# A change to a kernel

A Trainium2 kernel in Tile for eight cores. Each change is traced through the code before it is run; then its result is given, and at the end why.

## The inputs

From the reference program:

~~~python
kernel_name = 'mk_prb_d1_jaxref_r4_e2b38f'
~~~

The reference program's inputs, by name, type and shape, before any split over the cores:

~~~text
L0_attn_hidden_states: bfloat16 [2, 4096, 512]
L0_attn_Wq: bfloat16 [512, 512]
L0_attn_Wk: bfloat16 [512, 512]
L0_attn_Wv: bfloat16 [512, 512]
L0_attn_Wb: bfloat16 [512, 16]
L0_attn_o_norm_weight: bfloat16 [32]
L0_attn_Wo: bfloat16 [512, 512]
L0_ffn_gate_w: bfloat16 [512, 1536]
L0_ffn_up_w: bfloat16 [512, 1536]
L0_ffn_down_w: bfloat16 [1536, 512]
L0_ffn_gate_scale: bfloat16 [1536]
L0_ffn_up_scale: bfloat16 [1536]
L0_ffn_down_scale: bfloat16 [512]
~~~

## The kernel

This version passes the check below. Parts that the changes do not touch are left out, as marked.

~~~python
from itertools import islice
from concourse import mybir
import concourse.bass as bass
from concourse.masks import make_identity
from concourse.kernels.custom_comms.mesh import tile_mesh_allgather_device
from concourse.kernels.custom_comms.operand import get_peer_info
from concourse.libnrt import PhysicalAddress, logical_to_physical_core_id
BF = mybir.dt.bfloat16
F32 = mybir.dt.float32
I32 = mybir.dt.int32
I16 = mybir.dt.int16
ALU = mybir.AluOpType
ACTF = mybir.ActivationFunctionType
AX = mybir.AxisListType
MESH = ("core_a", "core_b", "hbm")
GROUPS = [list(range(8))]
def input_shard_spec():
    return {
        "L0_attn_hidden_states": (None, MESH, None),
        "L0_ffn_gate_w": (None, MESH),
        "L0_ffn_up_w": (None, MESH),
        "L0_ffn_down_w": (None, MESH),
        "L0_ffn_down_scale": (MESH,),
    }
def bc(ap, axis, n):
    a = ap.unsqueeze(axis)
    shape = list(a.shape)
    shape[axis] = n
    return a.to_broadcast(shape)
def rsqrt(nc, pool, x, n, tag):
    v = nc.vector
    y = pool.tile([128, n], F32, name=f"{tag}_y", tag="rs_y", bufs=2)
    t = pool.tile([128, n], F32, name=f"{tag}_t", tag="rs_t", bufs=1)
    h = pool.tile([128, n], F32, name=f"{tag}_h", tag="rs_h", bufs=1)
    v.tensor_single_scalar(out=t[:].bitcast(I32), in_=x[:].bitcast(I32), scalar=1, op=ALU.logical_shift_right)
    v.tensor_scalar(out=y[:].bitcast(I32), in0=t[:].bitcast(I32), scalar1=-1.0, scalar2=float(0x5F3759DF), op0=ALU.mult, op1=ALU.add)
    v.tensor_scalar(out=h[:], in0=x[:], scalar1=-0.5, scalar2=None, op0=ALU.mult)
    for _ in range(2):
        v.tensor_tensor(out=t[:], in0=y[:], in1=y[:], op=ALU.mult)
        v.tensor_tensor(out=t[:], in0=t[:], in1=h[:], op=ALU.mult)
        v.scalar_tensor_tensor(out=y[:], in0=t[:], scalar=1.5, in1=y[:], op0=ALU.add, op1=ALU.mult)
    return y
def kernel(tc, ins, outs):
# ... lines 44 to 47 left out
    PE = nc.tensor
    E = mybir.EngineType
    Q = [slice(32 * q, 32 * q + 32) for q in range(4)]
    H = [slice(0, 64), slice(64, 128)]
    ds_d = nc.dram_tensor("ffn_ds", [98304], BF)
    df_d = nc.dram_tensor("ffn_df", [8 * 98304], BF)
    land = [nc.dram_tensor(f"land{t}", [8, 128, 512], BF) for t in range(8)]
# ... lines 55 to 58 left out
    ppb = tc.psum_pool(name="ppb", bufs=2)
    pps = tc.psum_pool(name="pps", bufs=3)
    with const as const, sm as sm, work as work, big as big, ppb as ppb, pps as pps:
        def t4(name):
            return big.tile([128, 2048], BF, name=name, tag="t4", bufs=9)
        def nt(name):
            return big.tile([128, 4096], BF, name=name, tag="nt", bufs=4)
        def w1(name):
            return work.tile([128, 1024], BF, name=name, tag="w1", bufs=5)
        def psum2(name):
            return pps.tile([128, 2, 512], F32, name=name, tag="ps")
        turn = [0]
        def evac(out, in_):
            turn[0] += 1
            if turn[0] % 5 in (2, 4):
                nc.vector.tensor_copy(out, in_)
            else:
                nc.scalar.copy(out, in_)
        xe = nt("xe")
        xs = [xe[:, t * 512:t * 512 + 512] for t in range(8)]
        Wkq = nt("wkq")
        Wv_ = t4("wv")
        W = {"k": Wkq[:, 0:2048], "q": Wkq[:, 2048:4096], "v": Wv_[:]}
        wb = const.tile([128, 4, 16], BF, name="wb")
        def load_w(nm):
            nc.sync.dma_start(out=W[nm].rearrange("p (k n) -> p k n", k=4),
                              in_=ins["L0_attn_W" + nm].rearrange("(k p) n -> p k n", p=128))
# ... lines 86 to 93 left out
        fuse0 = const.tile([128, 12, 512], BF, name="fuse0")
        gsh, ush, dsh = (fuse0[:, 4 * i:4 * i + 4].rearrange("p a b -> p (a b)") for i in range(3))
        dsc = sm.tile([128, 64], BF, name="dsc", bufs=1)
        warm = const.tile([128, 512], BF, name="warm")
        nc.vector.memset(warm[:], 0.0)
        nc.scalar.activation(warm[:, 0:1], warm[:, 0:1], ACTF.Silu)
        wps = ppb.tile([128, 512], F32, name="wps", tag="pb")
        for i in range(16):
            PE.matmul(wps[:], warm[:, 0:128], warm[:], start=True, stop=True)
        ident = const.tile([128, 128], BF, name="ident")
        make_identity(nc, ident[:])
        i32t = const.tile([128, 32], BF, name="i32t")
        i64t = const.tile([128, 64], BF, name="i64t")
        mlow = const.tile([128, 64], BF, name="mlow")
        mupp = const.tile([128, 64], BF, name="mupp")
        minc = const.tile([128, 64], BF, name="minc")
        for t, val, cmp, step, mult in ((mlow, -1.0, ALU.is_gt, -1, 1), (mupp, -1.0, ALU.is_gt, 1, -1), (minc, 1.0, ALU.is_ge, 1, -1)):
# ... lines 111 to 114 left out
        with nc.allow_non_contiguous_dma(reason="column shards"):
            nc.gpsimd.dma_start(out=gsh[:, 0:768].rearrange("p (k n) -> p k n", k=4),
                                in_=ins["L0_ffn_gate_w"].rearrange("(k p) n -> p k n", p=128))
            nc.gpsimd.dma_start(out=ush[:, 0:768].rearrange("p (k n) -> p k n", k=4),
                                in_=ins["L0_ffn_up_w"].rearrange("(k p) n -> p k n", p=128))
            nc.gpsimd.dma_start(out=dsh[:, 0:768].rearrange("p (k n) -> p k n", k=12),
                                in_=ins["L0_ffn_down_w"].rearrange("(k p) n -> p k n", p=128))
            nc.gpsimd.dma_start(out=dsc[:], in_=ins["L0_ffn_down_scale"][:].partition_broadcast(128))
        ind = const.tile([128, 4], BF, name="ind")
        ind32 = const.tile([128, 4], BF, name="ind32")
# ... lines 125 to 129 left out
        xnT = const.tile([128, 4, 8, 128], BF, name="xnT")
        def norm(b):
            mv = sm.tile([128, 4, 2], F32, name="mv")
            for t in range(4):
                st = sm.tile([128, 6], F32, name="st")
                nc.vector.bn_stats(out=st[:], in_=xs[b * 4 + t])
                nc.vector.bn_aggr(out=mv[:, t, :], in_=st[:])
            ve = sm.tile([128, 4], F32, name="ve")
            nc.vector.tensor_scalar(out=ve[:], in0=mv[:, :, 1], scalar1=1e-5, scalar2=None, op0=ALU.add)
            rstd = rsqrt(nc, sm, ve, 4, "ln")
            for t2 in range(2):
                ps = pps.tile([128, 2, 1024], BF, name="pT", tag="ps")
                for j in range(2):
                    t = t2 * 2 + j
                    xn = w1("xn")
                    nc.vector.tensor_scalar(out=xn[:, 0:512], in0=xs[b * 4 + t], scalar1=mv[:, t, 0:1], scalar2=rstd[:, t:t + 1],
                                            op0=ALU.subtract, op1=ALU.mult)
                    for k in range(4):
                        PE.transpose(ps[:, j, k * 128:k * 128 + 128], xn[:, k * 128:k * 128 + 128], ident[:])
                    cp = nc.scalar.copy if j else nc.vector.tensor_copy
                    cp(xnT[:, :, b * 4 + t, :], ps[:, j, 0:512].rearrange("p (k n) -> p k n", k=4))
                yield
        wg = const.tile([128, 4, 1536], BF, name="wg")
        wu = const.tile([128, 4, 1536], BF, name="wu")
        wo = const.tile([128, 4, 512], BF, name="wo")
        onw = const.tile([128, 1], BF, name="onw")
        onwf = const.tile([128, 1], F32, name="onwf")
        wd = const.tile([128, 8, 12, 64], BF, name="wd")
        gsc = const.tile([128, 12], BF, name="gsc")
        usc = const.tile([128, 12], BF, name="usc")
        gscf = const.tile([128, 12], F32, name="gscf")
        uscf = const.tile([128, 12], F32, name="uscf")
        def weights():
            for sh in (gsh, ush, dsh):
                qm = t4("qm")
                src, e, m = sh[:, 0:768], sh[:, 1024:1792], qm[:].bitcast(F32)[:, 0:768]
                nc.vector.tensor_single_scalar(out=e.bitcast(I16), in_=src.bitcast(I16), scalar=0x7F80, op=ALU.bitwise_and)
                nc.vector.tensor_scalar(out=m, in0=e, scalar1=2.0 ** -6, scalar2=1.5 * 2.0 ** 20, op0=ALU.max, op1=ALU.mult)
                qs_ = t4("qsum")
                s = qs_[:].bitcast(F32)[:, 0:768]
                nc.gpsimd.tensor_tensor(out=s, in0=m, in1=src, op=ALU.add)
                nc.gpsimd.tensor_tensor(out=src, in0=s, in1=m, op=ALU.subtract)
            dv = dsh[:, 0:768].rearrange("p (k n) -> p k n", k=12)
            nc.gpsimd.tensor_tensor(out=dv, in0=dv, in1=bc(dsc[:], 1, 12), op=ALU.mult)
            nc.gpsimd.dma_start(out=ds_d[:].rearrange("(p f) -> p f", p=128), in_=dsh[:, 0:768])
            wg5 = wg[:].rearrange("p k (r n) -> p k r n", r=8)
            wu5 = wu[:].rearrange("p k (r n) -> p k r n", r=8)
            with tc.collective(replica_groups=GROUPS, shared_outs=[wg[:], wu[:], df_d[:]], sems=3) as cc:
                for sem, dst, full, sh, pat in ((cc.sems[0], wg5, wg[:], gsh[:, 0:768].rearrange("p (k n) -> p k n", k=4), "R p k n -> S p k R n"),
                                                (cc.sems[1], wu5, wu[:], ush[:, 0:768].rearrange("p (k n) -> p k n", k=4), "R p k n -> S p k R n"),
                                                (cc.sems[2], df_d[:], df_d[:], ds_d[:], "R c -> S (R c)")):
                    inc = cc.remote_dma_broadcast_einops(dst, sh, remote_sem=sem, repeat=pat)
                    cc.wait_inc(sem, inc, acquire=[full])
            nc.sync.dma_start(out=wo[:], in_=ins["L0_attn_Wo"].rearrange("(k p) n -> p k n", p=128))
            for q in range(4):
                nc.sync.dma_start(out=onw[Q[q], :], in_=ins["L0_attn_o_norm_weight"][:].unsqueeze(1))
            nc.sync.dma_start(out=wd[:], in_=df_d[:].rearrange("(r p k n) -> p r k n", r=8, p=128, k=12))
            with nc.allow_non_contiguous_dma(reason="per-channel scales"):
                nc.sync.dma_start(out=gsc[:], in_=ins["L0_ffn_gate_scale"].rearrange("(m p) -> p m", p=128))
                nc.sync.dma_start(out=usc[:], in_=ins["L0_ffn_up_scale"].rearrange("(m p) -> p m", p=128))
            nc.gpsimd.tensor_copy(gscf[:], gsc[:])
            nc.gpsimd.tensor_copy(uscf[:], usc[:])
            nc.gpsimd.tensor_copy(onwf[:], onw[:])
            nc.vector.tensor_scalar(out=wo[:], in0=wo[:], scalar1=onwf[:], scalar2=None, op0=ALU.mult)
        FU = [[fuse0[:, m] for m in range(12)], []]
        def ffn_gate_up(m, b):
            pg = ppb.tile([128, 512], F32, name="pg", tag="pb")
            for k in range(4):
                PE.matmul(pg[:], wg[:, k, m * 128:m * 128 + 128], xnT[:, k, b * 4:b * 4 + 4, :], start=k == 0, stop=k == 3)
            sg = work.tile([128, 512], BF, name="sg", bufs=2)
            nc.scalar.activation(sg[:], pg[:], ACTF.Silu, scale=gscf[:, m:m + 1])
            yield
            pu = ppb.tile([128, 512], F32, name="pu", tag="pb")
# ... lines 203 to 207 left out
        send = const.tile([128, 2, 4, 64], BF, name="send")
        ST = [{}, {}]
        qe = const.tile([128, 128], F32, name="qeps")
        def proj(b):
            S = ST[b]
            KQ = big.tile([128, 4, 4, 2, 128], BF, name="KQ", tag="kq", bufs=2)
            K4 = big.tile([128, 4, 16, 32], BF, name="K4", tag="k4", bufs=2)
            X = [big.tile([128, 2, 16, 96], BF, name="X", tag="x6", bufs=4) for _ in range(2)]
            S.update(KQ=KQ, K4=K4, X=X)
            ZE = big.tile([128, 9, 4, 64], BF, name="ZE", tag="ZE", bufs=2)
            S["ZE"] = ZE
            nc.gpsimd.memset(ZE[:, 1:9, :, 0:32], 0.0)
            nc.gpsimd.memset(ZE[:, 0, :, 32:64], 0.0)
            nc.gpsimd.tensor_copy(ZE[:, 0, :, 0:32], bc(i32t[:], 1, 4))
            pz = ppb.tile([128, 4, 16], F32, name="pz", tag="pb")
            for t in range(4):
                for k in range(4):
                    PE.matmul(pz[:, t, :], xnT[:, k, b * 4 + t, :], wb[:, k, :], start=k == 0, stop=k == 3)
            th = sm.tile([128, 64], F32, name="th")
            nc.scalar.activation(th[:], pz[:].rearrange("p t h -> p (t h)"), ACTF.Tanh, scale=0.5)
            sx = sm.tile([128, 128], F32, name="sx")
            nc.vector.tensor_scalar(out=sx[:, 64:128], in0=th[:], scalar1=0.5, scalar2=0.5, op0=ALU.mult, op1=ALU.add)
            kraw = []
            for t2 in range(2):
                pk = psum2("pk")
                for j in range(2):
                    for k in range(4):
                        PE.matmul(pk[:, j], xnT[:, k, b * 4 + t2 * 2 + j, :], W["k"][:, k * 512:k * 512 + 512], start=k == 0, stop=k == 3)
                ks = w1("ks")
                nc.scalar.activation(ks[:], pk[:].rearrange("p j n -> p (j n)"), ACTF.Square)
                kr = w1("kr")
                nc.scalar.copy(kr[:], pk[:].rearrange("p j n -> p (j n)"))
                nc.vector.tensor_reduce(out=sx[:, t2 * 32:t2 * 32 + 32], in_=ks[:].rearrange("p (h d) -> p h d", d=32), axis=AX.X, op=ALU.add)
                kraw.append(kr)
                yield
            nc.vector.tensor_scalar(out=sx[:, 0:64], in0=sx[:, 0:64], scalar1=1e-24, scalar2=None, op0=ALU.max)
            rs = rsqrt(nc, sm, sx, 128, "kb")
            sqb = sm.tile([128, 64], F32, name="sqb")
            ksc = sm.tile([128, 64], F32, name="ksc")
            nc.vector.tensor_tensor(out=sqb[:], in0=sx[:, 64:128], in1=rs[:, 64:128], op=ALU.mult)
            nc.vector.tensor_tensor(out=ksc[:], in0=sqb[:], in1=rs[:, 0:64], op=ALU.mult)
            for t2 in range(2):
                nc.vector.tensor_tensor(out=K4[:, 2 * t2:2 * t2 + 2].rearrange("p t h d -> p (t h) d"), in0=kraw[t2][:].rearrange("p (h d) -> p h d", d=32),
                                        in1=bc(ksc[:, t2 * 32:t2 * 32 + 32], 2, 32), op=ALU.mult)
                nc.gpsimd.tensor_copy(X[t2][:, :, :, 0:32], K4[:, 2 * t2:2 * t2 + 2])
            for g2 in range(2):
                pq = psum2("pq")
                for j in range(2):
                    g = g2 * 2 + j
                    for k in range(4):
                        PE.matmul(pq[:, j], W["q"][:, k * 512 + g * 128:k * 512 + g * 128 + 128], xnT[:, k, b * 4:b * 4 + 4, :], start=k == 0, stop=k == 3)
                    evac(KQ[:, :, g, :, 64:128], pq[:, j].rearrange("p (t c i) -> p t c i", t=4, c=2))
                yield
            V = t4("V")
            Vv = V[:].rearrange("p (t h i) -> p t h i", t=4, h=16)
            S["V"] = Vv
            for t2 in range(2):
                pv = psum2("pv")
                for j in range(2):
                    for k in range(4):
                        PE.matmul(pv[:, j], xnT[:, k, b * 4 + t2 * 2 + j, :], W["v"][:, k * 512:k * 512 + 512], start=k == 0, stop=k == 3)
                vr = w1("vr")
                nc.scalar.activation(vr[:], pv[:].rearrange("p j n -> p (j n)"), ACTF.Silu)
                nc.vector.tensor_tensor(out=Vv[:, 2 * t2:2 * t2 + 2].rearrange("p t h d -> p (t h) d"), in0=vr[:].rearrange("p (h d) -> p h d", d=32),
                                        in1=bc(sqb[:, t2 * 32:t2 * 32 + 32], 2, 32), op=ALU.mult)
                yield
            for t in range(4):
                ps = ppb.tile([128, 4, 128], BF, name="pT", tag="pb")
                for g in range(4):
                    PE.transpose(ps[:, g, :], K4[:, t, g * 4:g * 4 + 4].rearrange("p h d -> p (h d)"), ident[:])
                evac(KQ[:, t, :, :, 0:64], ps[:].rearrange("p g (c i) -> p g c i", c=2))
            yield
            qs = t4("qs")
            qsv = qs[:].rearrange("p (a c i) -> p a c i", a=16, c=2)
            KQa = KQ[:].rearrange("p t g c x -> p (t g) c x")
            nc.scalar.activation(qsv, KQa[:, :, :, 64:128], ACTF.Square)
            yield
            pqs = ppb.tile([128, 16, 4], F32, name="pqs", tag="pb")
            for tg in range(16):
                PE.matmul(pqs[:, tg, :], qs[:, tg * 128:tg * 128 + 128], ind[:], start=True, stop=True)
            nc.vector.tensor_scalar(out=qe[:, b * 64:b * 64 + 64], in0=pqs[:].rearrange("p a q -> p (a q)"), scalar1=1e-24, scalar2=32.0 * 1e-5, op0=ALU.max, op1=ALU.mult)
        def op64(lhsT, rhs, out, flip, acc=None):
            for sh in range(2):
                p = psum2("p64")
                if acc is not None:
                    for r in range(2):
                        for c in range(2):
                            PE.matmul(p[H[r], c].rearrange("p (s i) -> p s i", i=64), i64t[H[c], :], acc[H[c], r, sh * 8:sh * 8 + 8], start=True, stop=False)
                for s_ in range(8):
                    for r in range(2):
                        for c in range(2):
                            o = p[H[r], c] if flip else p[H[c], r]
                            PE.matmul(o[:, s_ * 64:s_ * 64 + 64], lhsT[H[c], r, sh * 8 + s_], rhs[H[c], r, sh * 8 + s_],
                                      start=acc is None, stop=acc is None or s_ == 7)
                evac(out[:, :, sh * 8:sh * 8 + 8], p[:].rearrange("p r (s i) -> p r s i", i=64))
                yield
        def op128(lhsT, rhs, out):
            for sq in range(4):
                p = psum2("p128")
                pv = p[:].rearrange("p c (s w i) -> p c s w i", s=4, w=2)
                for r in range(2):
                    for c in range(2):
                        PE.matmul(pv[H[r], c, :, 1], i64t[H[c], :], rhs[H[c], r, sq * 4:sq * 4 + 4, 1], start=True, stop=False, skip_group_check=True)
                for s_ in range(4):
                    for r in range(2):
                        for c in range(2):
                            PE.matmul(pv[H[r], c, s_], lhsT[H[c], r, sq * 4 + s_], rhs[H[c], r, sq * 4 + s_], start=False, stop=s_ == 3, skip_group_check=True)
                evac(out[:, :, sq * 4:sq * 4 + 4].rearrange("p r s w i -> p r (s w i)"), p[:])
                yield
        def stream(b, th):
            S = ST[b]
            KQ, K4, X, Vv, ZE = S["KQ"], S["K4"], S["X"][th], S["V"], S["ZE"]
            def m4(name):
                return t4(name)[:].rearrange("p (u s i) -> p u s i", u=2, s=16)
            def n8(name):
                return nt(name)[:].rearrange("p (u s w i) -> p u s w i", u=2, s=16, w=2)
            Ar, N0, M0 = m4("Ar"), m4("N0"), m4("M0")
            for u in range(2):
                for t in range(2):
                    p = psum2("pal")
                    pv = p[:].rearrange("p j (g w i) -> p j g w i", g=4, w=2)
                    for g in range(4):
                        for c in range(2):
                            for j in range(2):
                                q = Q[2 * u + j]
                                PE.matmul(pv[H[c], j, g], KQ[q, 2 * th + t, g, c, 0:64], KQ[q, 2 * th + t, g, c, :], start=True, stop=True)
                    av = Ar[:, u].rearrange("p (j t g) i -> p j t g i", j=2, t=2)
                    nc.scalar.copy(av[:, :, t], pv[:, :, :, 0])
                    xv = X[:, t].rearrange("p (g u j) x -> p u j g x", u=2, j=2)
                    xl_ = xv[:, u, :, :, 32:96]
                    nc.scalar.copy(xl_, pv[:, :, :, 1])
                    nc.gpsimd.tensor_tensor(out=xl_, in0=xl_, in1=minc[:].unsqueeze(1).unsqueeze(1).to_broadcast([128, 2, 4, 64]), op=ALU.mult)
                    if t == 0:
                        yield
                nc.vector.tensor_tensor(out=N0[:, u], in0=Ar[:, u], in1=bc(mlow[:], 1, 16), op=ALU.mult)
                nc.vector.tensor_tensor(out=M0[:, u], in0=Ar[:, u], in1=bc(mupp[:], 1, 16), op=ALU.mult)
                yield
            NT1 = n8("NT1"); M2 = m4("M2")
            yield from op64(N0, M0, M2, True)
            for sq in range(4):
                p = psum2("p128")
                pv = p[:].rearrange("p c (s w i) -> p c s w i", s=4, w=2)
                for r in range(2):
                    for c in range(2):
                        PE.matmul(pv[H[r], c, :, 1], i64t[H[c], :], N0[H[c], r, sq * 4:sq * 4 + 4], start=True, stop=False, skip_group_check=True)
                        PE.matmul(pv[H[r], c, :, 1], i64t[H[c], :], bc(i64t[H[c], :], 1, 4), start=False, stop=False, skip_group_check=True)
                for s_ in range(4):
                    for r in range(2):
                        for c in range(2):
                            PE.matmul(pv[H[r], c, s_, 0], M0[H[c], r, sq * 4 + s_], N0[H[c], r, sq * 4 + s_], start=False, stop=s_ == 3, skip_group_check=True)
                evac(NT1[:, :, sq * 4:sq * 4 + 4].rearrange("p r s w i -> p r (s w i)"), p[:])
                yield
            NT2 = n8("NT2"); M4 = m4("M4")
            yield from op64(NT1[:, :, :, 0], M2, M4, True)
            yield from op128(M2, NT1, NT2)
            NT3 = n8("NT3"); M8 = m4("M8")
            yield from op64(NT2[:, :, :, 0], M4, M8, True)
            yield from op128(M4, NT2, NT3)
            M16 = m4("M16"); T = m4("T")
            yield from op64(NT3[:, :, :, 0], M8, M16, True)
            yield from op64(M8, NT3[:, :, :, 1], T, True, acc=NT3[:, :, :, 1])
            for sh in range(2):
                p = psum2("pt4")
                for s_ in range(8):
                    for r in range(2):
                        for c in range(2):
                            PE.matmul(p[H[c], r, s_ * 64:s_ * 64 + 64], M16[H[c], r, sh * 8 + s_], T[H[c], r, sh * 8 + s_], start=True, stop=True)
                tv = T[:, :, sh * 8:sh * 8 + 8]
                nc.vector.tensor_tensor(out=tv, in0=p[:].rearrange("p r (s i) -> p r s i", i=64), in1=tv, op=ALU.add)
                yield
            W32 = t4("W32")[:, 0:1024].rearrange("p (u s i) -> p u s i", u=2, s=16)
            for src, last in ((T, False), (W32, True)):
                p = psum2("p32")
                for s_ in range(16):
                    for r in range(2):
                        for c in range(2):
                            PE.matmul(p[H[c], r, s_ * 32:s_ * 32 + 32], M16[H[c], r, s_], src[H[c], r, s_, 0:32], start=True, stop=True)
                pv = p[:].rearrange("p r (s i) -> p r s i", i=32)
                if last:
                    nc.vector.tensor_tensor(out=T[:, :, :, 0:32], in0=pv, in1=T[:, :, :, 0:32], op=ALU.add)
                else:
                    evac(W32, pv)
                yield 2
            for t in range(2):
                for hh in range(2):
                    p = psum2("pzg")
                    for k in range(4):
                        for j in range(2):
                            h = hh * 8 + j * 4 + k
                            g, hq = h // 4, h % 4
                            for c in range(2):
                                PE.matmul(p[H[c], j, k * 96:k * 96 + 96], T[H[c], hq // 2, (hq % 2) * 8 + t * 4 + g], X[H[c], t, h], start=True, stop=True)
                    evac(X[:, t, hh * 8:hh * 8 + 8].rearrange("p (j k) x -> p j (k x)", j=2), p[:, :, 0:384])
                    yield
            p = psum2("pe")
            for t in range(2):
                for g in range(4):
                    for hq in range(4):
                        h = g * 4 + hq
                        for c in range(2):
                            PE.matmul(p[Q[hq], c, (t * 4 + g) * 32:(t * 4 + g) * 32 + 32], X[H[c], t, h, 0:32], Vv[H[c], 2 * th + t, h], start=True, stop=True)
            for c in range(2):
                n0 = 1 + 4 * th + c
                evac(ZE[:, n0:n0 + 3:2, :, 32:64], p[:, c, 0:256].rearrange("p (t g i) -> p t g i", t=2, g=4))
            yield 2
            for t in range(2):
                p = psum2("pf")
                pv = p[:, :, 0:384].rearrange("p c (g x) -> p c g x", g=4)
                for g in range(4):
                    for hq in range(4):
                        h = g * 4 + hq
                        for c in range(2):
                            PE.matmul(pv[Q[hq], c, g], K4[H[c], 2 * th + t, h], X[H[c], t, h], start=True, stop=True)
                kv = KQ[:, 2 * th + t].rearrange("p g c x -> p c g x")
                nc.vector.tensor_tensor(out=kv[:, :, :, 0:32], in0=i32t[:].unsqueeze(1).unsqueeze(1).to_broadcast([128, 2, 4, 32]), in1=pv[:, :, :, 0:32], op=ALU.subtract)
                nc.vector.tensor_tensor(out=kv[:, :, :, 64:128], in0=kv[:, :, :, 64:128], in1=pv[:, :, :, 32:96], op=ALU.subtract)
                yield 2
            if th == 0:
                S["HO"] = t4("HO")[:].rearrange("p (t g c i) -> p t g c i", t=4, g=4, c=2)
            HO = S["HO"]
            p = psum2("po2")
            for t in range(2):
                for g in range(4):
                    for hq in range(4):
                        h = g * 4 + hq
                        for c in range(2):
                            PE.matmul(p[Q[hq], c, (t * 4 + g) * 64:(t * 4 + g) * 64 + 64], Vv[H[c], 2 * th + t, h], X[H[c], t, h, 32:96], start=True, stop=True)
            evac(HO[:, 2 * th:2 * th + 2].rearrange("p t g c i -> p c (t g) i"), p[:].rearrange("p c (a i) -> p c a i", i=64))
            yield 2
        def late(b):
            S = ST[b]
            KQ, ZE, HO = S["KQ"], S["ZE"], S["HO"]
            for n in range(8):
                t, c = n // 2, n % 2
                p = psum2("psn")
                pv = p[:, 0, 0:256].rearrange("p (g x) -> p g x", g=4)
                for g in range(4):
                    for hq in range(4):
                        PE.matmul(pv[Q[hq], g], KQ[Q[hq], t, g, c, 0:32], ZE[Q[hq], n, g, :], start=True, stop=True)
                nc.vector.tensor_tensor(out=ZE[:, n + 1], in0=pv, in1=ZE[:, n + 1], op=ALU.add)
                yield
            pt = sm.tile([128, 128], BF, name="pt")
            ptt = sm.tile([128, 128], BF, name="ptt")
            nc.vector.tensor_copy(pt[:].rearrange("p (g i) -> p g i", g=4), ZE[:, 8, :, 0:32])
            nc.vector.transpose(out=ptt[:], in_=pt[:])
            nc.vector.tensor_copy(send[:, b, :, 0:32], ptt[:].rearrange("p (g i) -> p g i", g=4))
            nc.vector.tensor_copy(send[:, b, :, 32:64], ZE[:, 8, :, 32:64])
            yield
        def late2(b):
            S = ST[b]
            KQ, ZE, HO = S["KQ"], S["ZE"], S["HO"]
            QE = t4("QE")[:].rearrange("p (t g c i) -> p t g c i", t=4, g=4, c=2)
            S["QE"] = QE
            for half in (0, 32):
                for t2 in range(2):
                    p = psum2("pqe")
                    pv = p[:].rearrange("p t (c g i) -> p t c g i", c=2, g=4)
                    for t in range(2):
                        for c in range(2):
                            for g in range(4):
                                for hq in range(4):
                                    PE.matmul(pv[Q[hq], t, c, g], ZE[Q[hq], (2 * t2 + t) * 2 + c, g, half:half + 32], KQ[Q[hq], 2 * t2 + t, g, c, 64:128], start=True, stop=True)
                    for t in range(2):
                        if half == 0:
                            evac(QE[:, 2 * t2 + t].rearrange("p g c i -> p c g i"), pv[:, t])
                        else:
                            ho = HO[:, 2 * t2 + t].rearrange("p g c i -> p c g i")
                            nc.vector.tensor_tensor(out=ho, in0=pv[:, t], in1=ho, op=ALU.add)
                    yield
        def run(*gens):
            gens = [list(g_) if isinstance(g_, tuple) else [g_, 1, 0] for g_ in gens]
            n = 0
            while gens:
                for g_ in list(gens):
                    if n < g_[2]:
                        continue
                    for _ in range(g_[1]):
                        if next(g_[0], "end") == "end":
                            gens.remove(g_)
                            break
                n += 1
        def seq(*gens):
            for g_ in gens:
                yield from g_
        def ffn(b, wait=0):
            for _ in range(wait):
                yield
            for m in range(12):
                if b and m % 6 == 0:
                    fz = big.tile([128, 6, 512], BF, name="fuse1", tag="x6", bufs=4)
                    FU[1] += [fz[:, i] for i in range(6)]
                yield from ffn_gate_up(m, b)
        XL, YX, SSEL = [], [], []
        def xload(b):
            xl = t4("xl")[:].rearrange("p (t n) -> p t n", t=4)
            nc.sync.dma_start(out=xl, in_=x_in[b].rearrange("(t p) n -> p t n", p=128))
            XL.append(xl)
        def exchange(b):
            allz = big.tile([128, 8, 4, 64], BF, name="allz", tag="k4", bufs=2)
            ST[b]["az"] = allz
            tile_mesh_allgather_device(tc, allz[:].rearrange("p r g s -> p r (g s)"), send[:, b].rearrange("p g s -> p (g s)"),
                                       "R p f -> S p R f", replica_groups=GROUPS)
            yield
        def prefix(b):
            az = ST[b]["az"]
            sall_ = w1("sall")
            sall = sall_[:].rearrange("p (r g i) -> p r g i", r=8, g=4)
            nc.gpsimd.memset(sall[:, 0], 0.0)
            nc.vector.tensor_copy(sall[:, 1], az[:, 0, :, 32:64])
            for j in range(1, 7):
                p = psum2("pj")
                pj = p[:, 0, 0:128].rearrange("p (g i) -> p g i", g=4)
                for g in range(4):
                    for hq in range(4):
                        PE.matmul(pj[Q[hq], g, :], az[Q[hq], j, g, 0:32], sall[Q[hq], j, g, :], start=True, stop=True)
                nc.vector.tensor_tensor(out=sall[:, j + 1], in0=pj, in1=az[:, j, :, 32:64], op=ALU.add)
                yield
            ssel = const.tile([128, 4, 32], BF, name=f"ssel{b}")
            nc.vector.tensor_copy(ssel[:].rearrange("p g i -> p (g i)"), sall_[:][:, bass.ds(pid * 128, 128)])
            SSEL.append(ssel)
            yield
        def attn_out(b):
            S = ST[b]
            OTv = t4("OT")[:].rearrange("p (t g n) -> p t g n", t=4, g=4)
            S["OT"] = OTv
            QEv = S["QE"].rearrange("p t g c i -> p t g (c i)")
            HOv = S["HO"].rearrange("p t g c i -> p t g (c i)")
            osq = t4("osq")[:].rearrange("p (t g n) -> p t g n", t=4, g=4)
            for g2 in range(2):
                p = psum2("pot")
                for j in range(2):
                    for hq in range(4):
                        PE.matmul(p[Q[hq], j].rearrange("p (t n) -> p t n", t=4), SSEL[b][Q[hq], 2 * g2 + j, :], QEv[Q[hq], :, 2 * g2 + j], start=True, stop=True)
                for j in range(2):
                    g = 2 * g2 + j
                    nc.vector.tensor_tensor(out=OTv[:, :, g], in0=p[:, j].rearrange("p (t n) -> p t n", t=4), in1=HOv[:, :, g], op=ALU.add)
                    nc.scalar.activation(osq[:, :, g], OTv[:, :, g], ACTF.Square)
                yield
            pos = psum2("pos")
            for t in range(4):
                for g in range(4):
                    PE.matmul(pos[:, 0, (t * 4 + g) * 4:(t * 4 + g) * 4 + 4], osq[:, t, g], ind32[:], start=True, stop=True)
            r2 = sm.tile([128, 64], F32, name="r2")
            nc.vector.tensor_tensor(out=r2[:], in0=pos[:, 0, 0:64], in1=qe[:, b * 64:b * 64 + 64], op=ALU.add)
            rr = rsqrt(nc, sm, r2, 64, "ro")
            rb = t4("rb")[:].rearrange("p (a i) -> p a i", i=32)
            for t2 in range(2):
                nc.vector.tensor_copy(rb[:, t2 * 32:t2 * 32 + 32], bc(rr[:, t2 * 32:t2 * 32 + 32], 2, 32))
            yield
            for t2 in range(2):
                p = psum2("pbr")
                for j in range(2):
                    for g in range(4):
                        a0 = ((2 * t2 + j) * 4 + g) * 4
                        PE.matmul(p[:, j, g * 128:g * 128 + 128], rb[:, a0:a0 + 4, :].rearrange("p a i -> p (a i)"), ident[:], start=True, stop=True)
                ov = OTv[:, 2 * t2:2 * t2 + 2].rearrange("p t g n -> p (t g n)")
                nc.vector.tensor_tensor(out=ov, in0=p[:].rearrange("p j n -> p (j n)"), in1=ov, op=ALU.mult)
                yield
        def down(b, t, py, last):
            for m in range(12):
                PE.matmul(py[:].rearrange("p (r n) -> p r n", r=8), FU[b][m][:, t * 128:t * 128 + 128], wd[:, :, m], start=m == 0, stop=last and m == 11)
                if m % 4 == 3:
                    yield
        def mix(b, t, py, first):
            for g in range(4):
                PE.matmul(py[:], ST[b]["OT"][:, t, g], wo[:, g, :], start=first and g == 0, stop=g == 3)
        def tiles0():
            for t in range(4):
                py = ppb.tile([128, 512], F32, name="py", tag="pb")
                yield from down(0, t, py, False)
                mix(0, t, py, False)
                nc.vector.tensor_tensor(out=XL[0][:, t], in0=py[:], in1=XL[0][:, t], op=ALU.add)
                yield
        def down1(n):
            xload(1)
            yx = nt("yx")[:].bitcast(F32).rearrange("p (t n) -> p t n", t=4)
            YX.append(yx)
            for t in range(n):
                py = ppb.tile([128, 512], F32, name="py", tag="pb")
                yield from down(1, t, py, True)
                nc.vector.tensor_tensor(out=yx[:, t], in0=py[:], in1=XL[1][:, t], op=ALU.add)
        def tile1(t, n):
            py = ppb.tile([128, 512], F32, name="pw", tag="pb")
            if t >= n:
                for _ in down(1, t, py, False):
                    pass
            mix(1, t, py, t < n)
            nc.vector.tensor_tensor(out=XL[1][:, t], in0=py[:], in1=YX[0][:, t] if t < n else XL[1][:, t], op=ALU.add)
        fill, owed = [None], [0.0]
        def pump(k):
            owed[0] += k
            while owed[0] >= 1:
                owed[0] -= 1
                next(fill[0], None)
        def drive(streams, chain, per, cper):
            streams, due = list(streams), 0.0
            while streams:
                for g_ in list(streams):
                    w = next(g_, "end")
                    if w == "end":
                        streams.remove(g_)
                        continue
                    pump(per * (w or 1))
                    due += cper
                    if due >= 1:
                        due -= 1
                        next(chain, None)
        def rest(chain, per):
            for _ in chain:
                pump(per)
        p0, p1 = proj(0), proj(1)
        with tc.manual_schedule(engines={E.PE, E.DVE, E.Activation}):
            for _ in norm(0):
                pass
            for q in range(4):
                nc.vector.tensor_copy(i32t[Q[q], :], ident[Q[q], Q[q]])
            for c in range(2):
                nc.vector.tensor_copy(i64t[H[c], :], ident[H[c], H[c]])
            weights()
            for _ in range(8):
                next(p0)
        with tc.manual_schedule(engines={E.PE}):
            f0 = ffn(0)
            fill[0] = seq(norm(1), islice(p1, 7), p0, islice(f0, 2), p1, f0)
            drive([stream(0, 0), stream(0, 1)], iter(()), 0.42, 0)
            fill[0] = seq(fill[0], ffn(1))
            chain = seq(late(0), exchange(0), late2(0), prefix(0), attn_out(0))
            drive([stream(1, 0), stream(1, 1)], chain, 0.3, 0.5)
            xload(0)
            rest(chain, 1)
            fill[0] = seq(fill[0], tiles0(), down1(2))
            rest(late(1), 1)
            for _ in exchange(1):
# ... lines 641 to 643 left out
            rest(attn_out(1), 1)
            for _ in fill[0]:
                pass
            for t in range(4):
# ... lines 648 to 668 left out
~~~

## The check

Each version is built for the chip and then run in the instruction-level simulator with its race detector on. The run must end, and the outputs must be finite and agree with the reference within bounds. A version can fail by a data race, a semaphore race, a deadlock, NaN or inf, wrong values, a read of memory that it has not written, or a refusal by the build. The simulator fills memory that was never written with NaN and refuses most reads of bytes that still belong to an earlier tile. Tile gives a tile its slot at its first write; tiles of one tag take their slots in the order in which the code first writes them, while other ready work may be reordered; a deadlock over slots is found when the kernel is built. The race detector takes semaphore waits and drains, with what follows from them, as order. Queue order serves between TensorE's matmuls and transposes, except in the row-tile case below; on another engine it does not order a compute instruction's write after an earlier compute instruction's read, whatever the distance. It also counts as data races, when nothing orders them, two engines on one PSUM bank and 32-partition quadrant, reads included; two matmuls from different row tiles of one tiling mode into one bank and quadrant; and two Pool instructions in which different Q7 cores both read or both write the same 16 partitions, the cores being counted from each operand's start partition. A wait on an engine's compute instruction covers its earlier compute instructions. Most reads of SBUF or PSUM bytes last written under another tensor's name are refused, padding included.

## Change 1, to the kernel above

~~~diff
--- before.py
+++ after.py
@@ -137,17 +137,15 @@
             ve = sm.tile([128, 4], F32, name="ve")
             nc.vector.tensor_scalar(out=ve[:], in0=mv[:, :, 1], scalar1=1e-5, scalar2=None, op0=ALU.add)
             rstd = rsqrt(nc, sm, ve, 4, "ln")
-            for t2 in range(2):
-                ps = pps.tile([128, 2, 1024], BF, name="pT", tag="ps")
-                for j in range(2):
-                    t = t2 * 2 + j
-                    xn = w1("xn")
-                    nc.vector.tensor_scalar(out=xn[:, 0:512], in0=xs[b * 4 + t], scalar1=mv[:, t, 0:1], scalar2=rstd[:, t:t + 1],
-                                            op0=ALU.subtract, op1=ALU.mult)
-                    for k in range(4):
-                        PE.transpose(ps[:, j, k * 128:k * 128 + 128], xn[:, k * 128:k * 128 + 128], ident[:])
-                    cp = nc.scalar.copy if j else nc.vector.tensor_copy
-                    cp(xnT[:, :, b * 4 + t, :], ps[:, j, 0:512].rearrange("p (k n) -> p k n", k=4))
+            for t in range(4):
+                ps = ppb.tile([128, 4, 128], BF, name="pT", tag="pb")
+                xn = w1("xn")
+                nc.vector.tensor_scalar(out=xn[:, 0:512], in0=xs[b * 4 + t], scalar1=mv[:, t, 0:1], scalar2=rstd[:, t:t + 1],
+                                        op0=ALU.subtract, op1=ALU.mult)
+                for k in range(4):
+                    PE.transpose(ps[:, k], xn[:, k * 128:k * 128 + 128], ident[:])
+                cp = nc.scalar.copy if t % 2 else nc.vector.tensor_copy
+                cp(xnT[:, :, b * 4 + t, :], ps[:])
                 yield
         wg = const.tile([128, 4, 1536], BF, name="wg")
         wu = const.tile([128, 4, 1536], BF, name="wu")
@@ -228,17 +226,24 @@
             sx = sm.tile([128, 128], F32, name="sx")
             nc.vector.tensor_scalar(out=sx[:, 64:128], in0=th[:], scalar1=0.5, scalar2=0.5, op0=ALU.mult, op1=ALU.add)
             kraw = []
-            for t2 in range(2):
-                pk = psum2("pk")
-                for j in range(2):
-                    for k in range(4):
-                        PE.matmul(pk[:, j], xnT[:, k, b * 4 + t2 * 2 + j, :], W["k"][:, k * 512:k * 512 + 512], start=k == 0, stop=k == 3)
+            for t in range(4):
+                if b == 0:
+                    if t % 2 == 0:
+                        pk2 = psum2("pk")
+                    pk = pk2[:, t % 2]
+                else:
+                    pk = ppb.tile([128, 512], F32, name="pk", tag="pb")[:]
+                for k in range(4):
+                    PE.matmul(pk, xnT[:, k, b * 4 + t, :], W["k"][:, k * 512:k * 512 + 512], start=k == 0, stop=k == 3)
                 ks = w1("ks")
-                nc.scalar.activation(ks[:], pk[:].rearrange("p j n -> p (j n)"), ACTF.Square)
-                kr = w1("kr")
-                nc.scalar.copy(kr[:], pk[:].rearrange("p j n -> p (j n)"))
-                nc.vector.tensor_reduce(out=sx[:, t2 * 32:t2 * 32 + 32], in_=ks[:].rearrange("p (h d) -> p h d", d=32), axis=AX.X, op=ALU.add)
-                kraw.append(kr)
+                nc.scalar.activation(ks[:, 0:512], pk, ACTF.Square)
+                if b:
+                    if t % 2 == 0:
+                        kr = w1("kr")
+                    nc.scalar.copy(kr[:, t % 2 * 512:t % 2 * 512 + 512], pk)
+                    pk = kr[:, t % 2 * 512:t % 2 * 512 + 512]
+                nc.vector.tensor_reduce(out=sx[:, t * 16:t * 16 + 16], in_=ks[:, 0:512].rearrange("p (h d) -> p h d", d=32), axis=AX.X, op=ALU.add)
+                kraw.append(pk)
                 yield
             nc.vector.tensor_scalar(out=sx[:, 0:64], in0=sx[:, 0:64], scalar1=1e-24, scalar2=None, op0=ALU.max)
             rs = rsqrt(nc, sm, sx, 128, "kb")
@@ -247,29 +252,27 @@
             nc.vector.tensor_tensor(out=sqb[:], in0=sx[:, 64:128], in1=rs[:, 64:128], op=ALU.mult)
             nc.vector.tensor_tensor(out=ksc[:], in0=sqb[:], in1=rs[:, 0:64], op=ALU.mult)
             for t2 in range(2):
-                nc.vector.tensor_tensor(out=K4[:, 2 * t2:2 * t2 + 2].rearrange("p t h d -> p (t h) d"), in0=kraw[t2][:].rearrange("p (h d) -> p h d", d=32),
-                                        in1=bc(ksc[:, t2 * 32:t2 * 32 + 32], 2, 32), op=ALU.mult)
+                for t in (2 * t2, 2 * t2 + 1):
+                    nc.vector.tensor_tensor(out=K4[:, t], in0=kraw[t].rearrange("p (h d) -> p h d", d=32),
+                                            in1=bc(ksc[:, t * 16:t * 16 + 16], 2, 32), op=ALU.mult)
                 nc.gpsimd.tensor_copy(X[t2][:, :, :, 0:32], K4[:, 2 * t2:2 * t2 + 2])
-            for g2 in range(2):
-                pq = psum2("pq")
-                for j in range(2):
-                    g = g2 * 2 + j
-                    for k in range(4):
-                        PE.matmul(pq[:, j], W["q"][:, k * 512 + g * 128:k * 512 + g * 128 + 128], xnT[:, k, b * 4:b * 4 + 4, :], start=k == 0, stop=k == 3)
-                    evac(KQ[:, :, g, :, 64:128], pq[:, j].rearrange("p (t c i) -> p t c i", t=4, c=2))
+            for g in range(4):
+                pq = ppb.tile([128, 512], F32, name="pq", tag="pb")
+                for k in range(4):
+                    PE.matmul(pq[:], W["q"][:, k * 512 + g * 128:k * 512 + g * 128 + 128], xnT[:, k, b * 4:b * 4 + 4, :], start=k == 0, stop=k == 3)
+                evac(KQ[:, :, g, :, 64:128], pq[:].rearrange("p (t c i) -> p t c i", t=4, c=2))
                 yield
             V = t4("V")
             Vv = V[:].rearrange("p (t h i) -> p t h i", t=4, h=16)
             S["V"] = Vv
-            for t2 in range(2):
-                pv = psum2("pv")
-                for j in range(2):
-                    for k in range(4):
-                        PE.matmul(pv[:, j], xnT[:, k, b * 4 + t2 * 2 + j, :], W["v"][:, k * 512:k * 512 + 512], start=k == 0, stop=k == 3)
+            for t in range(4):
+                pv = ppb.tile([128, 512], F32, name="pv", tag="pb")
+                for k in range(4):
+                    PE.matmul(pv[:], xnT[:, k, b * 4 + t, :], W["v"][:, k * 512:k * 512 + 512], start=k == 0, stop=k == 3)
                 vr = w1("vr")
-                nc.scalar.activation(vr[:], pv[:].rearrange("p j n -> p (j n)"), ACTF.Silu)
-                nc.vector.tensor_tensor(out=Vv[:, 2 * t2:2 * t2 + 2].rearrange("p t h d -> p (t h) d"), in0=vr[:].rearrange("p (h d) -> p h d", d=32),
-                                        in1=bc(sqb[:, t2 * 32:t2 * 32 + 32], 2, 32), op=ALU.mult)
+                nc.scalar.activation(vr[:, 0:512], pv[:], ACTF.Silu)
+                nc.vector.tensor_tensor(out=Vv[:, t], in0=vr[:, 0:512].rearrange("p (h d) -> p h d", d=32),
+                                        in1=bc(sqb[:, t * 16:t * 16 + 16], 2, 32), op=ALU.mult)
                 yield
             for t in range(4):
                 ps = ppb.tile([128, 4, 128], BF, name="pT", tag="pb")
@@ -300,7 +303,7 @@
                             PE.matmul(o[:, s_ * 64:s_ * 64 + 64], lhsT[H[c], r, sh * 8 + s_], rhs[H[c], r, sh * 8 + s_],
                                       start=acc is None, stop=acc is None or s_ == 7)
                 evac(out[:, :, sh * 8:sh * 8 + 8], p[:].rearrange("p r (s i) -> p r s i", i=64))
-                yield
+                yield 0.65
         def op128(lhsT, rhs, out):
             for sq in range(4):
                 p = psum2("p128")
@@ -313,7 +316,7 @@
                         for c in range(2):
                             PE.matmul(pv[H[r], c, s_], lhsT[H[c], r, sq * 4 + s_], rhs[H[c], r, sq * 4 + s_], start=False, stop=s_ == 3, skip_group_check=True)
                 evac(out[:, :, sq * 4:sq * 4 + 4].rearrange("p r s w i -> p r (s w i)"), p[:])
-                yield
+                yield 0.15
         def stream(b, th):
             S = ST[b]
             KQ, K4, X, Vv, ZE = S["KQ"], S["K4"], S["X"][th], S["V"], S["ZE"]
@@ -335,13 +338,17 @@
                     nc.scalar.copy(av[:, :, t], pv[:, :, :, 0])
                     xv = X[:, t].rearrange("p (g u j) x -> p u j g x", u=2, j=2)
                     xl_ = xv[:, u, :, :, 32:96]
-                    nc.scalar.copy(xl_, pv[:, :, :, 1])
-                    nc.gpsimd.tensor_tensor(out=xl_, in0=xl_, in1=minc[:].unsqueeze(1).unsqueeze(1).to_broadcast([128, 2, 4, 64]), op=ALU.mult)
+                    mi = minc[:].unsqueeze(1).unsqueeze(1).to_broadcast([128, 2, 4, 64])
+                    if t:
+                        nc.vector.tensor_tensor(out=xl_, in0=pv[:, :, :, 1], in1=mi, op=ALU.mult)
+                    else:
+                        nc.scalar.copy(xl_, pv[:, :, :, 1])
+                        nc.gpsimd.tensor_tensor(out=xl_, in0=xl_, in1=mi, op=ALU.mult)
                     if t == 0:
-                        yield
+                        yield 0.35
                 nc.vector.tensor_tensor(out=N0[:, u], in0=Ar[:, u], in1=bc(mlow[:], 1, 16), op=ALU.mult)
                 nc.vector.tensor_tensor(out=M0[:, u], in0=Ar[:, u], in1=bc(mupp[:], 1, 16), op=ALU.mult)
-                yield
+                yield 0.35
             NT1 = n8("NT1"); M2 = m4("M2")
             yield from op64(N0, M0, M2, True)
             for sq in range(4):
@@ -356,7 +363,7 @@
                         for c in range(2):
                             PE.matmul(pv[H[r], c, s_, 0], M0[H[c], r, sq * 4 + s_], N0[H[c], r, sq * 4 + s_], start=False, stop=s_ == 3, skip_group_check=True)
                 evac(NT1[:, :, sq * 4:sq * 4 + 4].rearrange("p r s w i -> p r (s w i)"), p[:])
-                yield
+                yield 0.15
             NT2 = n8("NT2"); M4 = m4("M4")
             yield from op64(NT1[:, :, :, 0], M2, M4, True)
             yield from op128(M2, NT1, NT2)
@@ -374,7 +381,7 @@
                             PE.matmul(p[H[c], r, s_ * 64:s_ * 64 + 64], M16[H[c], r, sh * 8 + s_], T[H[c], r, sh * 8 + s_], start=True, stop=True)
                 tv = T[:, :, sh * 8:sh * 8 + 8]
                 nc.vector.tensor_tensor(out=tv, in0=p[:].rearrange("p r (s i) -> p r s i", i=64), in1=tv, op=ALU.add)
-                yield
+                yield 0.75
             W32 = t4("W32")[:, 0:1024].rearrange("p (u s i) -> p u s i", u=2, s=16)
             for src, last in ((T, False), (W32, True)):
                 p = psum2("p32")
@@ -387,7 +394,7 @@
                     nc.vector.tensor_tensor(out=T[:, :, :, 0:32], in0=pv, in1=T[:, :, :, 0:32], op=ALU.add)
                 else:
                     evac(W32, pv)
-                yield 2
+                yield 1.4
             for t in range(2):
                 for hh in range(2):
                     p = psum2("pzg")
@@ -398,7 +405,7 @@
                             for c in range(2):
                                 PE.matmul(p[H[c], j, k * 96:k * 96 + 96], T[H[c], hq // 2, (hq % 2) * 8 + t * 4 + g], X[H[c], t, h], start=True, stop=True)
                     evac(X[:, t, hh * 8:hh * 8 + 8].rearrange("p (j k) x -> p j (k x)", j=2), p[:, :, 0:384])
-                    yield
+                    yield 0.65
             p = psum2("pe")
             for t in range(2):
                 for g in range(4):
@@ -409,7 +416,7 @@
             for c in range(2):
                 n0 = 1 + 4 * th + c
                 evac(ZE[:, n0:n0 + 3:2, :, 32:64], p[:, c, 0:256].rearrange("p (t g i) -> p t g i", t=2, g=4))
-            yield 2
+            yield 1.7
             for t in range(2):
                 p = psum2("pf")
                 pv = p[:, :, 0:384].rearrange("p c (g x) -> p c g x", g=4)
@@ -421,7 +428,7 @@
                 kv = KQ[:, 2 * th + t].rearrange("p g c x -> p c g x")
                 nc.vector.tensor_tensor(out=kv[:, :, :, 0:32], in0=i32t[:].unsqueeze(1).unsqueeze(1).to_broadcast([128, 2, 4, 32]), in1=pv[:, :, :, 0:32], op=ALU.subtract)
                 nc.vector.tensor_tensor(out=kv[:, :, :, 64:128], in0=kv[:, :, :, 64:128], in1=pv[:, :, :, 32:96], op=ALU.subtract)
-                yield 2
+                yield 0.75
             if th == 0:
                 S["HO"] = t4("HO")[:].rearrange("p (t g c i) -> p t g c i", t=4, g=4, c=2)
             HO = S["HO"]
@@ -433,7 +440,7 @@
                         for c in range(2):
                             PE.matmul(p[Q[hq], c, (t * 4 + g) * 64:(t * 4 + g) * 64 + 64], Vv[H[c], 2 * th + t, h], X[H[c], t, h, 32:96], start=True, stop=True)
             evac(HO[:, 2 * th:2 * th + 2].rearrange("p t g c i -> p c (t g) i"), p[:].rearrange("p c (a i) -> p c a i", i=64))
-            yield 2
+            yield 1.7
         def late(b):
             S = ST[b]
             KQ, ZE, HO = S["KQ"], S["ZE"], S["HO"]
@@ -473,19 +480,7 @@
                         else:
                             ho = HO[:, 2 * t2 + t].rearrange("p g c i -> p c g i")
                             nc.vector.tensor_tensor(out=ho, in0=pv[:, t], in1=ho, op=ALU.add)
-                    yield
-        def run(*gens):
-            gens = [list(g_) if isinstance(g_, tuple) else [g_, 1, 0] for g_ in gens]
-            n = 0
-            while gens:
-                for g_ in list(gens):
-                    if n < g_[2]:
-                        continue
-                    for _ in range(g_[1]):
-                        if next(g_[0], "end") == "end":
-                            gens.remove(g_)
-                            break
-                n += 1
+                    yield 1.2
         def seq(*gens):
             for g_ in gens:
                 yield from g_
@@ -593,13 +588,16 @@
                     pass
             mix(1, t, py, t < n)
             nc.vector.tensor_tensor(out=XL[1][:, t], in0=py[:], in1=YX[0][:, t] if t < n else XL[1][:, t], op=ALU.add)
-        fill, owed = [None], [0.0]
+        fill, owed, rate = [None], [0.0], [2.2]
+        def pace(r):
+            rate[0] = r
+            yield from ()
         def pump(k):
-            owed[0] += k
+            owed[0] += k * rate[0]
             while owed[0] >= 1:
                 owed[0] -= 1
                 next(fill[0], None)
-        def drive(streams, chain, per, cper):
+        def drive(streams, chain, cper):
             streams, due = list(streams), 0.0
             while streams:
                 for g_ in list(streams):
@@ -607,12 +605,14 @@
                     if w == "end":
                         streams.remove(g_)
                         continue
-                    pump(per * (w or 1))
+                    pump(w)
                     due += cper
                     if due >= 1:
                         due -= 1
-                        next(chain, None)
+                        w = next(chain, None)
+                        pump(w or 0.2)
         def rest(chain, per):
+            rate[0] = 1
             for _ in chain:
                 pump(per)
         p0, p1 = proj(0), proj(1)
@@ -624,15 +624,15 @@
             for c in range(2):
                 nc.vector.tensor_copy(i64t[H[c], :], ident[H[c], H[c]])
             weights()
-            for _ in range(8):
+            for _ in range(14):
                 next(p0)
         with tc.manual_schedule(engines={E.PE}):
             f0 = ffn(0)
-            fill[0] = seq(norm(1), islice(p1, 7), p0, islice(f0, 2), p1, f0)
-            drive([stream(0, 0), stream(0, 1)], iter(()), 0.42, 0)
-            fill[0] = seq(fill[0], ffn(1))
+            fill[0] = seq(norm(1), islice(p1, 13), pace(0.72), p0, islice(f0, 2), p1, f0)
+            drive([stream(0, 0), stream(0, 1)], iter(()), 0)
+            fill[0] = seq(fill[0], pace(0.42), ffn(1))
             chain = seq(late(0), exchange(0), late2(0), prefix(0), attn_out(0))
-            drive([stream(1, 0), stream(1, 1)], chain, 0.3, 0.5)
+            drive([stream(1, 0), stream(1, 1)], chain, 0.5)
             xload(0)
             rest(chain, 1)
             fill[0] = seq(fill[0], tiles0(), down1(2))
~~~

### Trace

1. The diff, in order.
 - `norm`: transposes go into one-bank `pb` tiles `[128, 4, 128]` BF, four yields for two.
 - `proj` k: four token tiles. `b == 0` keeps k in the PSUM tile `pk2` (tag `ps`), while `b == 1` uses `pb` and copies to half of `kr` (tag `w1`).
 - `proj` K4, q and v: K4 is written per t, q and v use `pb`, and `vr` uses 512 columns.
 - `stream`: for `t == 1` the mask multiply moves from ACT plus Pool to one DVE operation out of PSUM. Yields carry fractions.
 - `run` is removed; `pace`, `rate`, `pump`, `drive` and `rest` change; 8 becomes 14 and 7 becomes 13.

2. Norm. `cp(xnT[:, :, b * 4 + t, :], ps[:])` has shape [128,4,128] on both sides. The tile holds 1 KiB per partition, so it fits one bank, and each transpose writes 128 contiguous bf16 with even runs. `pb` has two slots. In the manually ordered section DVE runs xn0, cp0, xn1, xn2, cp2, xn3 while ACT runs cp1 and cp3. cp0 waits only for transposes of xn0, which was issued before it. No cycle.

3. Yield counts in `proj`. Before: 2+2+2+1+1 = 8, matching `range(8)`. Now: 4+4+4+1+1 = 14. After 14 nexts p0 stands after `qs`, with only `pqs` left, as before. `islice(p1, 13)` stops after the K4 transposes, where 7 stopped before. The counts agree.

4. k for `b == 0`. `pk2` is made at t=0 and t=2, so kraw holds slices of two `ps` tiles out of three slots until K4 is written. Does something else need `ps` in between? norm, pz, pq, pv, pT and pqs all use `pb`, and p0's 14 steps run back to back. The streams start later. K4 multiplies `kraw[t]` (PSUM) by `bc(ksc...)` (SBUF): one PSUM tensor input, which VectorE may take. The shape is [128,16,32] on all three operands.
 Could ACT's Square and DVE's K4 read meet in one bank? K4 needs ksc, which needs sx, which needs the reduce of ks, which needs that Square. They are ordered by data.

5. k for `b == 1`. `kr` is made at t=0 and t=2. The halves are 0:512 and 512:1024, and each is written before K4 reads it. The `w1` first writes run ks0, kr0, ks1, ks2, kr2, ks3, then vr0 to vr3, over five slots. ks3 needs ks0 released (its reduce); vr0 needs at most kr0 released (K4 for t=1). Both are earlier work that waits for nothing later. The `pb` tile `pk` is read only by ACT (Square, copy) and is then released. Unwritten halves of `ks` and `vr` are never read: every use is `[:, 0:512]`.

6. Indices. sx is written at `t * 16`, four times 16 = 64 columns, in the (t, h) order that ksc and sqb use at `t * 16`. `Vv[:, t]` and `K4[:, t]` are [128,16,32]. The Pool copy to `X[t2]` follows both K4 halves in code.

7. The mask multiply. `pv[:, :, :, 1]` is p,j,g,i = [128,2,4,64]; `xl_` is p,j,g,x = [128,2,4,64]; mi has the same shape. Only pv is in PSUM. New here: ACT reads `pv[:, :, :, 0]` while DVE reads `pv[:, :, :, 1]`, and both lie in the same two banks. The Trainium skill's PSUM page says that reads against reads collide too. Does anything order them? Both go through one tile, and Tile serialises any same-bank pair of two engines within one tensor. That closes it. The Pool multiply for t=0 keeps its in-place form, tracked by Tile; columns 0:32 of X, copied by Pool, are disjoint.

8. The yields. `drive` now calls `pump(w)` without `or 1`, so a bare yield would give `None * rate`. Stream yields: 0.35, 0.35, op64 0.65, the NT1 loop 0.15, op128 0.15, 0.75, 1.4, 0.65, 1.7, 0.75, 1.7. No bare one remains in the printed stream. The chain has bare yields, covered by `w or 0.2`; an exhausted chain also gives None. `pace` sets the rate at its first next and yields nothing, so `seq` passes on at once.

9. Is p1 complete before stream(1) reads `S["KQ"]` and V? One stream weighs 1.4+6.5+0.6+1.2+1.5+2.8+2.6+1.7+1.5+1.7 = 21.5, so two weigh 43. At rate 2.2, 17 pumps (norm 4, p1 13) take about 7.7 units. Pump 18 sets 0.72, finishes p0's pqs and enters f0. Pump 20 writes p1's qs, and pump 21 finishes p1, near unit 12. That is far below 43.

10. Slots of `t4` (nine), whose order moved. When the streams start, wv, V0 and qs0 are live, plus Ar, N0, M0 twice: nine. M2 twice replaces Ar twice: nine again. V1 is first written at pump 13. Cumulative units: 2.8 after four rounds, 5.4 after op64, 5.85 then 6.0 in the second NT1 round; 13/2.2 = 5.91, so V1 falls after stream b's sq=1.
 V1 then waits until N0/M0 are released at sq=3, two rounds on in PE order. Must PE pass something that needs V1? Pump 14 brings pv1 into the second `pb` slot; pv0 is freed by Silu into vr, not by V1. The NT1 evacuations use `nt` slots. So PE reaches sq=3, N0/M0 are freed, and V1 gets a slot before M4 is first written. In the old pace V1 fell at weight 7/0.42 = 16.7, 8.3 per stream, also inside the NT1 loop.
 Later: wv ends at pump 16 and qs0 at pump 18. With M4 and M8 the live set is V0, V1, qs1, M4 twice, M8 twice = 7; at M16 and T, V0, V1, M8, M16, T = 8; with W32, V0, V1, M16, T, W32 = 8. HO fits.

11. Slots of `nt` (four): xe, Wkq, NT1 twice. NT2 comes at about 4.6 units per stream, 9.2 in all, by which time norm(1) and p1's k and q matmuls (pump 12, about 5.5 units) precede it in PE order. No cycle.

12. Second drive. Streams still have 38 yields each, so at 0.5 the chain gets 38 nexts, at the same stream points as before. ffn(1) follows f0, so `fuse1` takes `x6` slots of stream 0, already finished. `rest` sets the rate to 1; leftover fill is drained by `for _ in fill[0]`. Only pace changes.

13. Parts of ffn_gate_up and the tail are left out; a use of `run` there cannot be seen, and the printed lines have none.

14. Weighing. No certain fault was found. The riskiest new access is DVE and ACT reading the same pv banks, closed by Tile's same-bank serialisation within a tensor; next is V1's wait, closed by the release of N0/M0 at sq=3. The forecast is that the version should pass, with the slot order as the remaining risk.

Verdict before the run: it passes the check (chance of passing: 82 in 100).

### Result

The version passed the check.

## Why change 1 passed

A near version deadlocked:

~~~text
concourse.bass_interp.DeadlockException: Deadlock detected!
Tile NT2_1147 (needed by I-1332, InstTensorCopy from kernel.py::74) is waiting for a slot of tag 'nt' of pool 'bigp' (bufs=4); all of that tag's slots are held by NT1_689, NT1_733, NT2_1101, wkq_115.
Tile p128_1427 (needed by I-1428, InstMatmult from kernel.py::313) is waiting for a slot of tag 'ps' of pool 'pps' (bufs=3); all of that tag's slots are held by p128_1311, p128_1355, p128_1399.
Tile allz_3997 (needed by I-3999, InstRemoteDMABroadcastHostgenTriggerAnt from custom_comms/mesh.py::135) is waiting for a slot of tag 'k4' of pool 'bigp' (bufs=2); all of that tag's slots are held by K4_309, K4_846.
[cut]
~~~

From that version to this one:

~~~diff
--- before.py
+++ after.py
@@ -589,11 +589,14 @@
             mix(1, t, py, t < n)
             nc.vector.tensor_tensor(out=XL[1][:, t], in0=py[:], in1=YX[0][:, t] if t < n else XL[1][:, t], op=ALU.add)
-        fill, owed = [None], [0.0]
+        fill, owed, rate = [None], [0.0], [2.2]
+        def pace(r):
+            rate[0] = r
+            yield from ()
         def pump(k):
-            owed[0] += k
+            owed[0] += k * rate[0]
             while owed[0] >= 1:
                 owed[0] -= 1
                 next(fill[0], None)
-        def drive(streams, chain, per, cper):
+        def drive(streams, chain, cper):
             streams, due = list(streams), 0.0
             while streams:
@@ -603,11 +606,12 @@
                         streams.remove(g_)
                         continue
-                    pump(per * w)
+                    pump(w)
                     due += cper
                     if due >= 1:
                         due -= 1
                         w = next(chain, None)
-                        pump(per * (w or 0.2))
+                        pump(w or 0.2)
         def rest(chain, per):
+            rate[0] = 1
             for _ in chain:
                 pump(per)
@@ -625,9 +629,9 @@
         with tc.manual_schedule(engines={E.PE}):
             f0 = ffn(0)
-            fill[0] = seq(norm(1), islice(p1, 13), p0, islice(f0, 2), p1, f0)
-            drive([stream(0, 0), stream(0, 1)], iter(()), 1.0, 0)
-            fill[0] = seq(fill[0], ffn(1))
+            fill[0] = seq(norm(1), islice(p1, 13), pace(0.72), p0, islice(f0, 2), p1, f0)
+            drive([stream(0, 0), stream(0, 1)], iter(()), 0)
+            fill[0] = seq(fill[0], pace(0.42), ffn(1))
             chain = seq(late(0), exchange(0), late2(0), prefix(0), attn_out(0))
-            drive([stream(1, 0), stream(1, 1)], chain, 0.55, 0.5)
+            drive([stream(1, 0), stream(1, 1)], chain, 0.5)
             xload(0)
             rest(chain, 1)
~~~

The easiest place to break is tag `nt`, with `bufs=4`. When `stream(0, 0)` and `stream(0, 1)` first need their `NT2` tiles, the slots belong to `xe`, `Wkq` and the two `NT1` tiles. `xe` ends with `norm(1)`; `Wkq` ends with the last `pq` matmuls of `proj(1)`, which the filler issues.

Each stream yields 1.4 + 1.3 + 0.6 + 1.3 = 4.6 before `NT2`, so 9.2 for two. The last q matmuls come at the twelfth pump: four of `norm(1)`, four for k, four for q.

The near version paced at 1.0, so only nine pumps were done at 9.2. One `NT2` took a slot (likely `xe`'s), and `NT2_1147` found `wkq_115` still held. Its evacuation could not run, the three `p128` tiles filled tag `ps`, and `p128_1427` stopped PE, whose order is fixed by `tc.manual_schedule(engines={E.PE})`. The last q matmuls stood behind it.

Here `rate` starts at 2.2 and `pace(0.72)` follows the thirteenth step of `p1`, so pump twelve falls at 12/2.2 = 5.45. The rule, that a tile waits for a slot of its tag, is printed in the message. The build and the simulator passed; no chip run is shown.

The trace in hindsight. The forecast was right. Step 11 decided it: it names `xe`, `Wkq` and `NT1` twice as the four holders, puts `NT2` at 9.2 units and the q matmuls at pump 12, about 5.5 units. Those are the tag and tile of the near version's message. The closing step nevertheless ranked the DVE and ACT bank reads and `V1`'s slot as riskier; the near failure points to step 11 instead.



The result settles the doubt over slot order, including `V1`'s wait in step 10, and the doubt over `run` in the left-out lines of step 13: the version built and ran. Step 7 relied on Tile's same-bank serialisation within one tensor, and the detector reported nothing there.

To carry over. When a change re-paces filler work against streams in a fixed PE order, count for each full tag the pump that issues the last read of each old tile, and check that it comes before the stream's first write of the tile that needs that slot.
